# A change to a kernel

A Trainium2 kernel in raw Bass. Each change is traced through the code before it is run; then its result is given, and at the end why.

## The inputs

The reference program's inputs, by name, type and shape:

~~~text
x: float32 [8, 256, 512]
ctx_2048: float32 [8, 256, 512]
L0_attn_Wq: float32 [512, 512]
L0_attn_Wk: float32 [512, 128]
L0_attn_Wv: float32 [512, 128]
L0_attn_Wo: float32 [512, 512]
L0_xattn_Wq: float32 [512, 512]
L0_xattn_bq: float32 [512]
L0_xattn_Wk: float32 [512, 512]
L0_xattn_bk: float32 [512]
L0_xattn_Wv: float32 [512, 512]
L0_xattn_bv: float32 [512]
L0_xattn_Wo: float32 [512, 512]
L0_xattn_bo: float32 [512]
L0_ffn_gate_weight: float32 [64, 512]
L0_ffn_inv_mapping: int32 [8, 8]
L0_ffn_mask_up_W: float32 [8, 512, 8]
L0_ffn_gate_W: float32 [8, 352, 512]
L0_ffn_gate_qa: float32 [8, 8, 8, 512]
L0_ffn_gate_qb: float32 [8, 8, 352, 8]
L0_ffn_gate_scale: float32 [8, 352]
L0_ffn_up_W: float32 [8, 352, 512]
L0_ffn_up_qa: float32 [8, 8, 8, 512]
L0_ffn_up_qb: float32 [8, 8, 352, 8]
L0_ffn_up_scale: float32 [8, 352]
L0_ffn_down_W: float32 [8, 512, 352]
L0_ffn_down_qa: float32 [8, 8, 8, 352]
L0_ffn_down_qb: float32 [8, 8, 512, 8]
L0_ffn_down_scale: float32 [8, 512]
L0_ffn_sh_gate_W: float32 [704, 512]
L0_ffn_sh_up_W: float32 [704, 512]
L0_ffn_sh_down_W: float32 [512, 704]
~~~

## The kernel

This version passes the check below. Parts that the changes do not touch are left out, as marked.

~~~python
from contextlib import ExitStack
import concourse.bass as bass
from concourse import mybir
ALU = mybir.AluOpType
ACT = mybir.ActivationFunctionType
F32, F32R = mybir.dt.float32, mybir.dt.float32r
AX_X = mybir.AxisListType.X
P = 128
B, S, D = 8, 256, 512
T = B * S
NT = T // P
KC = D // P
TB = 512
NB = T // TB
F, K8, R8, I = 8, 8, 8, 352
# ... lines 16 to 22 left out
KV, G, HD = 4, 4, 32
NEG = -1e30
NH = KV * G
# ... lines 26 to 38 left out
        self.eng, self.sem, self.per, self.turn, self.n = eng, sem, per, turn, 0
# ... lines 40 to 54 left out
        self.done = 0
    def split(self, loads, sync=None, gpsimd=None):
        nc, before = self.nc, self.done
# ... lines 58 to 82 left out
def attention(nc, splitter, A, ident, bo, x2T, xtok):
    with ExitStack() as ctx:
        def sb(name, shape, dt=F32):
            return ctx.enter_context(nc.sbuf_tensor(name, shape, dt))
        def sem(name):
            return ctx.enter_context(nc.semaphore(name))
# ... lines 89 to 101 left out
        PT = sb("PT", [P, 2, KV, 3 * P])
        OH, OL = sb("OH", [P, G, S], F32R), sb("OL", [P, G, S], F32R)
        nm, sums, rinv = (sb(n, [P, 2, 8]) for n in ("nm", "sums", "rinv"))
# ... lines 105 to 110 left out
        consts, const_r, past = sem("consts"), sem("const_r"), sem("past")
# ... lines 112 to 114 left out
        t_done, pt_act, pt_dve, o_done, oh_rdy, ol_rdy = (sem(n) for n in ("t_done", "pt_act", "pt_dve", "o_done", "oh_rdy", "ol_rdy"))
# ... lines 116 to 126 left out
        def constants(pool):
            nc.gpsimd.memset(mask_f[:], 0.0).then_inc(consts, 1)
            nc.gpsimd.memset(half[:], -0.5).then_inc(consts, 1)
            nc.gpsimd.memset(KH[:].bitcast(F32), 0.0).then_inc(consts, 1)
            nc.gpsimd.memset(KL[:].bitcast(F32), 0.0).then_inc(consts, 1)
            pool.wait_ge(consts, 1)
            nc.gpsimd.affine_select(out=mask_f[:, :, 0:P], in_=mask_f[:, :, 0:P], compare_op=ALU.is_ge, fill=NEG,
                                    base=0, pattern=[[0, KV], [-1, P]], channel_multiplier=1).then_inc(consts, 1)
            nc.gpsimd.affine_select(out=mask_f[:, 0:2, P:P + S], in_=mask_f[:, 0:2, P:P + S], compare_op=ALU.is_ge, fill=NEG,
                                    base=P, pattern=[[0, 2], [-1, S]], channel_multiplier=1).then_inc(consts, 1)
# ... lines 137 to 174 left out
        def _(act):
# ... lines 176 to 180 left out
            def k_high(b):
                act.wait_ge(proj_done, NPJ * b + 1)
                after(act, s_done, U * G * b)
                for kv in range(KV):
                    rows = slice(HD * kv, HD * kv + HD)
                    done = copy(KH[rows, kv, :], s_ps[0][rows, 0:S])
# ... lines 187 to 193 left out
            def exps(b, g):
                u = g % 2
                for unit, kvs in enumerate(((0, 1, 2, 3), (0, 1), (2, 3))):
                    act.wait_ge(max_rdy, U * (G * b + g) + unit + 1)
                    for kv in kvs:
                        n = kv if unit == 0 else 4 + kv
                        probs, keys = (p0, P) if unit == 0 else (p1, S)
                        at = (kv - kvs[0]) * keys
                        done = nc.scalar.activation(probs[:, u, kv, :], s_ps[unit][:, at:at + keys], ACT.Exp,
                                                    bias=nm[:, u, n:n + 1], accum_out=sums[:, u, n:n + 1])
                    done.then_inc(exp_done, 1)
            def pt_copy(b, g):
                act.wait_ge(t_done, G * b + g + 1)
                copy(PT[:, g % 2, :, 0:P], t_ps[0][:])
                copy(PT[:, g % 2, :, 2 * P:3 * P], t_ps[2][:]).then_inc(pt_act, 1)
            def o_copy(b, g):
                act.wait_ge(o_done, G * b + g + 1)
                copy(OH[:, g, :], j_ps[g % 2][:, 0:S]).then_inc(oh_rdy, 1)
# ... lines 212 to 216 left out
            act.wait_ge(consts, 6)
# ... lines 218 to 255 left out
        def _(dve):
            sub = lambda out, a, b: nc.vector.tensor_tensor(out, a, b, ALU.subtract)
            def split_x(b):
                dve.wait_ge(xh_rdy, b + 1)
                sub(XL[:], xT[:], XH[:].bitcast(F32)).then_inc(xl_rdy, 1)
            def k_low(b):
                dve.wait_ge(hi_rdy, (G + 1) * b + 1)
                for kv in range(KV):
                    rows = slice(HD * kv, HD * kv + HD)
                    done = sub(KL[rows, kv, :], s_ps[0][rows, 0:S], KH[rows, kv, :].bitcast(F32))
# ... lines 266 to 280 left out
            def pt_copy(b, g):
                dve.wait_ge(t_done, G * b + g + 1)
                nc.vector.tensor_copy(PT[:, g % 2, :, P:2 * P], t_ps[1][:]).then_inc(pt_dve, 1)
            def o_low(b, g):
                dve.wait_ge(oh_rdy, G * b + g + 1)
                sub(OL[:, g, :], j_ps[g % 2][:, 0:S], OH[:, g, :].bitcast(F32)).then_inc(ol_rdy, 1)
# ... lines 287 to 355 left out
        def _(pe):
            mm = nc.tensor.matmul
            def three(out, wh, wl, xh, xl, first, last):
                mm(out, wh, xh, start=first, stop=False)
                mm(out, wh, xl, start=False, stop=False)
                return mm(out, wl, xh, start=False, stop=last)
# ... lines 362 to 367 left out
            def queries(b, g):
# ... lines 369 to 372 left out
                for k in range(KC):
                    c = slice(g * P, (g + 1) * P)
                    done = three(s_ps[(g + 1) % 3][:, 0:S], WQH[:, k, c], WQL[:, k, c], XH[:, k, :], XL[:, k, :], k == 0, k == KC - 1)
                done.then_inc(proj_done, 1)
            def vals(b):
                after(pe, r_rdy, 2 * b - 1)
                for i in range(2):
                    for k in range(KC):
                        done = mm(j_ps[0][:, i * P:(i + 1) * P], xT[:, k, i * P:(i + 1) * P], wv[:, k, :],
                                  start=(k == 0), stop=(k == KC - 1), skip_group_check=True)
                done.then_inc(proj_done, 1)
            def scores(b, g):
                for unit, i, kv, keys, m in ((0, 0, slice(0, 4), slice(0, P), mask0), (1, 1, slice(0, 2), slice(0, S), mask1),
                                             (2, 1, slice(2, 4), slice(0, S), mask1)):
# ... lines 387 to 390 left out
                    q = slice(i * P, (i + 1) * P)
                    out = s_ps[unit][:].rearrange("p (v s) -> p v s", v=4 if unit == 0 else 2)
                    three(out, QH[:, g, q], QL[:, g, q], KH[:, kv, keys], KL[:, kv, keys], True, False)
                    mm(out, identR[:], m[:], start=False, stop=True).then_inc(s_done, 1)
# ... lines 395 to 403 left out
                    nc.tensor.transpose(t_ps[1][:, kv, :], p1[:, u, kv, 0:P], ident[:])
                    done = nc.tensor.transpose(t_ps[2][:, kv, :], p1[:, u, kv, P:S], ident[:])
                done.then_inc(t_done, 1)
            def values(b, g):
                u = g % 2
                pe.wait_ge(pt_act, G * b + g + 1)
                pe.wait_ge(pt_dve, G * b + g + 1)
                if g == 0:
                    pe.wait_ge(v_rdy, b + 1)
                if g < 2:
                    after(pe, r_rdy, 2 * b)
                else:
                    pe.wait_ge(ol_rdy, G * b + g - 1)
                for kv in range(KV):
                    mm(j_ps[g % 2][HD * kv:HD * kv + HD, 0:S], V[:, 0, HD * kv:HD * kv + HD], PT[:, u, kv, 0:S],
                       start=True, stop=False)
                for kv in range(KV):
                    done = mm(j_ps[g % 2][HD * kv:HD * kv + HD, P:S], V[:, 1, HD * kv:HD * kv + HD], PT[:, u, kv, S:S + P],
                              start=False, stop=True)
                done.then_inc(o_done, 1)
            def outputs(b):
                for i in range(2):
                    for g in range(G):
                        t = slice(i * P, (i + 1) * P)
                        if i == 0:
                            pe.wait_ge(ol_rdy, G * b + g + 1)
                        done = three(j_ps[i][:], OH[:, g, t], OL[:, g, t], WOH[:, g, :], WOL[:, g, :], g == 0, g == G - 1)
                    done.then_inc(wo_done, 1)
            def turn_rows(b):
                pe.wait_ge(pt_act, G * (b + 1))
                pe.wait_ge(pt_dve, G * (b + 1))
                for i in range(2):
                    pe.wait_ge(xs_rdy, 2 * b + i + 1)
                    for c in range(KC):
                        done = nc.tensor.transpose(t_ps[i][:, c, :], xs[:, i, c * P:(c + 1) * P], ident[:])
                    done.then_inc(xt_done, 1)
            pe.wait_ge(l_w, 32)
            pe.wait_ge(const_r, 3)
            keys(0)
            for g in range(G):
                queries(0, g)
            def batch(b, first, last):
                scores(b, 0)
                if not first:
                    turn_rows(b - 1)
                scores(b, 1)
                vals(b)
                turn(b, 0)
                scores(b, 2)
                values(b, 0)
                turn(b, 1)
                scores(b, 3)
                values(b, 1)
                turn(b, 2)
                if last:
                    values(b, 2)
                    turn(b, 3)
                    values(b, 3)
                else:
                    keys(b + 1)
                    values(b, 2)
                    queries(b + 1, 0)
                    queries(b + 1, 1)
                    turn(b, 3)
                    queries(b + 1, 2)
                    queries(b + 1, 3)
                    values(b, 3)
                outputs(b)
                if last:
                    turn_rows(b)
            over_batches(pe, batch)
def cross(nc, splitter, A, ident, x2T, xtok):
    with ExitStack() as ctx:
        def sb(name, shape, dt=F32):
            return ctx.enter_context(nc.sbuf_tensor(name, shape, dt))
        def sem(name):
            return ctx.enter_context(nc.semaphore(name))
        WH = [sb(f"xW{n}H", [P, KC, D], F32R) for n in "qkv"]
        WL = [sb(f"xW{n}L", [P, KC, D], F32R) for n in "qkv"]
        WOH, WOL = sb("xWoH", [P, KC, D], F32R), sb("xWoL", [P, KC, D], F32R)
# ... lines 484 to 490 stand in the diff
                sp.dma_start(qk_bias[32 * g:32 * g + 32, :, :], A["xbqk"]).then_inc(l_b, 16)
            sp.dma_start(v_bias[:], A["xbv"].partition_broadcast(P)).then_inc(l_b, 16)
            sp.dma_start(c_raw[:], A["cT"][:, :, 0:S]).then_inc(l_c, 16)
# ... lines 494 to 501 stand in the diff
                    nc.gpsimd.affine_select(out=part, in_=part, compare_op=ALU.is_ge, fill=NEG, base=(15, -16)[u],
                                            pattern=[[0, 8], [0, NH]], channel_multiplier=(-1, 1)[u]).then_inc(consts, 1)
        splitter.split([(A["xw" + "qkv"[n]], WH[n][:], WL[n][:]) for n in (1, 2, 0)] + [(A["xwo"], WOH[:], WOL[:])],
                       first_loads, constants)
        CH, CL = sb("xCH", [P, KC, S], F32R), sb("xCL", [P, KC, S], F32R)
        XH, XL = sb("xXH", [P, KC, S], F32R), sb("xXL", [P, KC, S], F32R)
        OH, OL = sb("xOH", [P, 2, KC, P], F32R), sb("xOL", [P, 2, KC, P], F32R)
        TQ, TK = (sb(f"t{n}", [P, 2, NH, 32]) for n in "qk")
        VR, VT = sb("vr", [P, 2, NH, HD]), sb("xVT", [P, 32, HD])
        pr = sb("pr", [P, 4, 8, 32])
        top, sums, rinv = (sb("x" + n, [P, 4, 8]) for n in ("top", "sums", "rinv"))
        xs = sb("xxs", [P, 2, D])
        st, mv, ve, rstd = sb("xst", [P, 2, 6]), sb("xmv", [P, 2, 2]), sb("xve", [P, 2]), sb("xrstd", [P, 2])
        so_ps = ctx.enter_context(nc.psum_tensor("so_ps", [P, 4, 512], F32))
        j_ps = [ctx.enter_context(nc.psum_tensor(f"xj_ps{i}", [P, 512], F32)) for i in range(3)]
        t_ps = ctx.enter_context(nc.psum_tensor("xt_ps", [P, 4, P], F32))
        scores_of = so_ps[:, :, 0:S].rearrange("p k (m g) -> p k m g", g=32)
        past = sem("x_past")
        ch_rdy, cl_rdy, xh_rdy, xl_rdy = sem("x_ch"), sem("x_cl"), sem("x_xh"), sem("x_xl")
        proj_done, kt_rdy, vr_rdy, qt_rdy = sem("x_proj"), sem("x_kt"), sem("x_vr"), sem("x_qt")
        kb_rdy, vb_rdy, qb_rdy = sem("x_kb"), sem("x_vb"), sem("x_qb")
        s_done, max_rdy, sub_rdy, exp_done, sum_rdy, rinv_rdy, norm_rdy = (
            sem("x_" + n) for n in ("s_done", "max_rdy", "sub_rdy", "exp_done", "sum_rdy", "rinv_rdy", "norm_rdy"))
        vt_rdy, pb_rdy, o_done, oh_rdy, ol_rdy = (sem("x_" + n) for n in ("vt_rdy", "pb_rdy", "o_done", "oh_rdy", "ol_rdy"))
        wo_done, r_rdy, ve_rdy, rstd_rdy, xs_rdy, xt_done, xt_rdy, xtok_rdy = (
            sem("x_" + n) for n in ("wo_done", "r_rdy", "ve_rdy", "rstd_rdy", "xs_rdy", "xt_done", "xt_rdy", "xtok_rdy"))
        dve_steps = sem("x_dve_steps")
        NPJ = 3 * 2
        def over_pipeline(eng, body):
            body(0, True, False)
            with eng.Fori(1, B - 2) as b:
                body(b, False, False)
            body(B - 2, False, False)
            body(B - 1, False, True)
        def ahead(b, n):
            return not isinstance(b, int) or b + n < B
        block = ctx.enter_context(nc.Block())
        @block.sync
        def _(sp):
            def context(b):
                sp.wait_ge(cl_rdy, b)
                alone(sp, past)
                sp.dma_start(c_raw[:], A["cT"][:, :, bass.ds(b * S, S)]).then_inc(l_c, 16)
            context(1)
            context(2)
            with sp.Fori(1, B - 2) as b:
                context(b + 2)
        @block.gpsimd
        def _(pool):
            add = lambda out, a, b: nc.gpsimd.tensor_tensor(out, a, b, ALU.add)
            def keys_biased(b, s):
                pool.wait_ge(kt_rdy, 2 * b + s + 1)
                add(TK[:, s], TK[:, s], qk_bias[:, 1, :].unsqueeze(2).to_broadcast([P, NH, 32])).then_inc(kb_rdy, 1)
            def queries_biased(b, s):
                pool.wait_ge(qt_rdy, 2 * b + s + 1)
                add(TQ[:, s], TQ[:, s], qk_bias[:, 0, :].unsqueeze(2).to_broadcast([P, NH, 32])).then_inc(qb_rdy, 1)
            def values_biased(b, s):
                pool.wait_ge(vr_rdy, 2 * b + s + 1)
                add(VR[:, s].rearrange("p h d -> p (h d)"), VR[:, s].rearrange("p h d -> p (h d)"), v_bias[:]).then_inc(vb_rdy, 1)
            def divide(b, w):
                pool.wait_ge(rinv_rdy, 2 * b + w + 1)
                part = slice(2 * w, 2 * w + 2)
                nc.gpsimd.tensor_tensor(pr[:, part], pr[:, part], rinv[:, part].unsqueeze(3).to_broadcast([P, 2, 8, 32]),
                                        ALU.mult).then_inc(norm_rdy, 1)
            def deviation(b, i):
                pool.wait_ge(ve_rdy, 2 * b + i + 1)
                nc.gpsimd.tensor_tensor(rstd[:, i:i + 1], ve[:, i:i + 1], half[:, i:i + 1], ALU.pow).then_inc(rstd_rdy, 1)
            def rows_out(b, i):
                pool.wait_ge(xs_rdy, 2 * b + i + 1)
                alone(pool, past)
                nc.gpsimd.tensor_copy(xtok[:, bass.ds(2 * b + i, 1), :], xs[:, i:i + 1, :]).then_inc(xtok_rdy, 1)
            pool.wait_ge(l_b, 80)
            for s in range(2):
                keys_biased(0, s)
            for s in range(2):
                values_biased(0, s)
            for s in range(2):
                queries_biased(0, s)
            def batch(b, first, last):
                if not first:
                    deviation(b - 1, 0)
                    deviation(b - 1, 1)
                divide(b, 0)
                divide(b, 1)
                if not last:
                    keys_biased(b + 1, 0)
                    keys_biased(b + 1, 1)
                if not first:
                    rows_out(b - 1, 0)
                    rows_out(b - 1, 1)
                if not last:
                    values_biased(b + 1, 0)
                    values_biased(b + 1, 1)
                    queries_biased(b + 1, 0)
                    queries_biased(b + 1, 1)
                if last:
                    deviation(b, 0)
                    deviation(b, 1)
                    rows_out(b, 0)
                    rows_out(b, 1)
            over_batches(pool, batch)
        @block.scalar
        def _(act):
            copy = lambda out, src: nc.scalar.activation(out, src, ACT.Copy)
            def context_high(b):
                act.wait_ge(l_c, 16 * (b + 1))
                after(act, proj_done, NPJ * (b - 1) + 4)
                copy(CH[:], c_raw[:]).then_inc(ch_rdy, 1)
            def x_high(b):
                after(act, proj_done, NPJ * b)
                if not isinstance(b, int):
                    alone(act, past)
                copy(XH[:], x2T[:, :, bass.ds(b * S, S)]).then_inc(xh_rdy, 1)
            def values_out(b, s):
                act.wait_ge(proj_done, NPJ * b + 2 + s + 1)
                after(act, vt_rdy, b)
                copy(VR[:, s].rearrange("p h d -> p (h d)"), j_ps[(2 + s) % 3][:]).then_inc(vr_rdy, 1)
            def exps(b, w):
                act.wait_ge(sub_rdy, 2 * b + w + 1)
                nc.scalar.activation(pr[:, 2 * w:2 * w + 2], pr[:, 2 * w:2 * w + 2], ACT.Exp).then_inc(exp_done, 1)
            def o_high(b, s):
                act.wait_ge(o_done, b + 1)
                after(act, wo_done, 2 * (b - 1) + s + 1)
                copy(OH[:, s].rearrange("p c (g k m) -> p k (c g) m", g=4, k=4),
                     so_ps[:, :, S + P * s:S + P * s + P].rearrange("p k (x m) -> p k x m", m=8)).then_inc(oh_rdy, 1)
            def features_out(b, i):
# ... lines 628 to 634 stand in the diff
            x_high(0)
            values_out(0, 0)
            values_out(0, 1)
            context_high(1)
            x_high(1)
            def batch(b, first, last):
                exps(b, 0)
                exps(b, 1)
                if not first:
                    if ahead(b, 1):
                        values_out(b + 1, 0)
                    features_out(b - 1, 0)
                    if ahead(b, 1):
                        values_out(b + 1, 1)
                    features_out(b - 1, 1)
                else:
                    values_out(b + 1, 0)
                    values_out(b + 1, 1)
                if ahead(b, 2):
                    context_high(b + 2)
                o_high(b, 0)
                o_high(b, 1)
                if ahead(b, 2):
                    x_high(b + 2)
                if last:
                    features_out(b, 0)
                    features_out(b, 1)
            over_pipeline(act, batch)
        @block.vector
        def _(dve):
            sub = lambda out, a, b: nc.vector.tensor_tensor(out, a, b, ALU.subtract)
            def context_low(b):
                dve.wait_ge(ch_rdy, b + 1)
                sub(CL[:], c_raw[:], CH[:].bitcast(F32)).then_inc(cl_rdy, 1)
            def x_low(b):
                dve.wait_ge(xh_rdy, b + 1)
                if not isinstance(b, int):
                    alone(dve, past)
                sub(XL[:], x2T[:, :, bass.ds(b * S, S)], XH[:].bitcast(F32)).then_inc(xl_rdy, 1)
            def keys_turned(b, s):
                dve.wait_ge(proj_done, NPJ * b + s + 1)
                after(dve, s_done, b)
                nc.vector.transpose(TK[:, s], j_ps[s][:].rearrange("p (h d) -> p h d", h=NH)).then_inc(kt_rdy, 1)
            def queries_turned(b, s):
                dve.wait_ge(proj_done, NPJ * b + 4 + s + 1)
                after(dve, s_done, b)
                nc.vector.transpose(TQ[:, s], j_ps[(4 + s) % 3][:].rearrange("p (h d) -> p h d", h=NH)).then_inc(qt_rdy, 1)
            def values_turned(b):
                dve.wait_ge(vb_rdy, 2 * (b + 1))
                after(dve, o_done, b)
                nc.vector.transpose(VT[:].rearrange("p t d -> p d t"), VR[:].rearrange("p s h d -> p d (s h)")).then_inc(vt_rdy, 1)
            def less_maxima(b, w):
                part = slice(2 * w, 2 * w + 2)
                dve.wait_ge(s_done, b + 1)
                nc.vector.tensor_reduce(top[:, part], scores_of[:, part], AX_X, ALU.max).then_inc(max_rdy, 1)
                dve.wait_ge(max_rdy, 2 * b + w + 1)
                sub(pr[:, part], scores_of[:, part], top[:, part].unsqueeze(3).to_broadcast([P, 2, 8, 32])).then_inc(sub_rdy, 1)
            def reciprocals(b, w):
                part = slice(2 * w, 2 * w + 2)
                dve.wait_ge(exp_done, 2 * b + w + 1)
                nc.vector.tensor_reduce(sums[:, part], pr[:, part], AX_X, ALU.add).then_inc(sum_rdy, 1)
                dve.wait_ge(sum_rdy, 2 * b + w + 1)
# ... lines 697 to 707 stand in the diff
                    so_ps[:, :, S + P * s:S + P * s + P].rearrange("p k (x m) -> p k x m", m=8),
                    OH[:, s].bitcast(F32).rearrange("p c (g k m) -> p k (c g) m", g=4, k=4)).then_inc(ol_rdy, 1)
            def residual(b, i, own):
                dve.wait_ge(wo_done, 2 * b + i + 1)
                after(dve, xt_done, 2 * (b - 1) + i + 1)
                after(dve, xtok_rdy, 2 * (b - 1) + i + 1)
                nc.vector.tensor_tensor(xs[:, i:i + 1, :], j_ps[i][:].unsqueeze(1), xtok[:, bass.ds(2 * b + i, 1), :],
                                        ALU.add).then_inc(r_rdy, 1)
                dve.wait_ge(r_rdy, 2 * b + i + 1)
                own.did(nc.vector.bn_stats(st[:, i, :], xs[:, i, :]))
                own.settle()
                alone(dve, past)
                own.did(nc.vector.bn_aggr(mv[:, i, :], st[:, i, :]))
                own.settle()
                nc.vector.tensor_scalar(ve[:, i:i + 1], mv[:, i, 1:2], EPS, None, ALU.add).then_inc(ve_rdy, 1)
            def norm_out(b, i):
                dve.wait_ge(rstd_rdy, 2 * b + i + 1)
                nc.vector.tensor_scalar(xs[:, i, :], xs[:, i, :], mv[:, i, 0:1], rstd[:, i:i + 1],
                                        ALU.subtract, ALU.mult).then_inc(xs_rdy, 1)
            context_low(0)
            x_low(0)
            keys_turned(0, 0)
            keys_turned(0, 1)
            context_low(1)
            queries_turned(0, 0)
            queries_turned(0, 1)
            values_turned(0)
            x_low(1)
            def batch(b, first, last):
                own = Steps(dve, dve_steps, 4, b)
                less_maxima(b, 0)
                less_maxima(b, 1)
                if ahead(b, 1):
                    keys_turned(b + 1, 0)
                reciprocals(b, 0)
                reciprocals(b, 1)
                if not first:
                    norm_out(b - 1, 0)
                    norm_out(b - 1, 1)
                if ahead(b, 1):
                    keys_turned(b + 1, 1)
                probs_turned(b, 0)
                probs_turned(b, 1)
                if ahead(b, 2):
                    context_low(b + 2)
                o_low(b, 0)
                o_low(b, 1)
                if ahead(b, 1):
                    queries_turned(b + 1, 0)
                    values_turned(b + 1)
                    queries_turned(b + 1, 1)
                if ahead(b, 2):
                    x_low(b + 2)
                residual(b, 0, own)
                residual(b, 1, own)
                own.close()
                if last:
                    norm_out(b, 0)
                    norm_out(b, 1)
            over_pipeline(dve, batch)
        @block.tensor
        def _(pe):
            mm = nc.tensor.matmul
            def three(out, wh, wl, xh, xl, first, last):
                mm(out, wh, xh, start=first, stop=False)
                mm(out, wh, xl, start=False, stop=False)
                return mm(out, wl, xh, start=False, stop=last)
            def project(b, n):
                rank, s = n // 2, n % 2
                if n == 0:
                    pe.wait_ge(cl_rdy, b + 1)
                if n == 4:
                    pe.wait_ge(xl_rdy, b + 1)
                if n < 2:
                    after(pe, r_rdy, 2 * (b - 2) + n + 1)
                elif n == 2:
                    after(pe, qt_rdy, 2 * b)
                elif n < 5:
                    pe.wait_ge(kt_rdy, 2 * b + n - 2)
                else:
                    pe.wait_ge(vr_rdy, 2 * b + 1)
                w = (1, 2, 0)[rank]
                xh, xl = (XH, XL) if rank == 2 else (CH, CL)
                t = slice(s * P, (s + 1) * P)
                for k in range(KC):
                    done = three(j_ps[n % 3][:], xh[:, k, t], xl[:, k, t], WH[w][:, k, :], WL[w][:, k, :], k == 0, k == KC - 1)
                done.then_inc(proj_done, 1)
            def scores(b):
                after(pe, sub_rdy, 2 * b)
                for k in range(4):
                    mm(so_ps[:, k, 0:S], identR[:], apart[:].rearrange("p m u h -> p (m u h)"), start=True, stop=False,
                       skip_group_check=True)
                pe.wait_ge(kb_rdy, 2 * (b + 1))
                pe.wait_ge(qb_rdy, 2 * (b + 1))
                alone(pe, past)
                for m in range(8):
                    for n in range(4):
                        for g in range(4):
                            k, rows = (n + g) % 4, slice(32 * g, 32 * g + 32)
                            done = mm(so_ps[rows, k, 32 * m:32 * m + 32], TQ[rows, :, :, 8 * k + m].rearrange("p s h -> p (s h)"),
                                      TK[rows, :, :, 8 * k + m].rearrange("p s h -> p (s h)"), start=False, stop=True,
                                      skip_group_check=True)
                done.then_inc(s_done, 1)
            def values(b):
                pe.wait_ge(vt_rdy, b + 1)
# ... lines 813 to 825 stand in the diff
                if projected:
                    pe.wait_ge((vr_rdy, qt_rdy)[i], 2 * (b + 1) + 2 - i)
                else:
                    after(pe, r_rdy, 2 * (b - 1) + i + 1)
                for k in range(KC):
                    done = three(j_ps[i][:], OH[:, i, k, :], OL[:, i, k, :], WOH[:, k, :], WOL[:, k, :], k == 0, k == KC - 1)
                done.then_inc(wo_done, 1)
            def turn_rows(b, i):
                pe.wait_ge(xs_rdy, 2 * b + i + 1)
                after(pe, xt_rdy, 2 * b + i)
                for c in range(KC):
                    done = nc.tensor.transpose(t_ps[:, c, :], xs[:, i, c * P:(c + 1) * P], ident[:])
                done.then_inc(xt_done, 1)
            pe.wait_ge(const_r, 2)
            for n in range(NPJ):
                project(0, n)
            def batch(b, first, last):
                scores(b)
                if not last:
                    project(b + 1, 0)
                    project(b + 1, 1)
                    project(b + 1, 2)
                if not first:
                    turn_rows(b - 1, 0)
                if not last:
                    project(b + 1, 3)
                if not first:
                    turn_rows(b - 1, 1)
                values(b)
                if not last:
                    project(b + 1, 4)
                    project(b + 1, 5)
                outputs(b, 0, not last)
                outputs(b, 1, not last)
                if last:
                    turn_rows(b, 0)
                    turn_rows(b, 1)
            over_batches(pe, batch)
class Landing:
    def __init__(self, nc, ctx, A):
        self.nc, self.A = nc, A
        self.gu = [ctx.enter_context(nc.sbuf_tensor(f"gu_raw{j}", [P, KC, 2, M], F32)) for j, M in enumerate(ITILES)]
        self.dw = ctx.enter_context(nc.sbuf_tensor("dw_raw", [P, NI, D], F32))
        self.l_gu = [ctx.enter_context(nc.semaphore(f"l_gu{j}")) for j in range(NI)]
        self.l_dw = ctx.enter_context(nc.semaphore("l_dw"))
    def load_gu(self, sp, e, j):
        at, M = KC * 2 * P * j, ITILES[j]
        sp.dma_start(self.gu[j][:].rearrange("p k s m -> p (k s m)"),
                     self.A["gu"][e, :, at:at + KC * 2 * M]).then_inc(self.l_gu[j], 16)
    def load_dw(self, sp, e):
        dw = self.A["dw"]
        sp.dma_start(self.dw[:, 0:NI - 1, :], dw[e, 0:(NI - 1) * P, :].rearrange("(j p) n -> p j n", p=P)).then_inc(self.l_dw, 16)
        sp.dma_start(self.dw[0:ITILES[-1], NI - 1, :], dw[e, (NI - 1) * P:I, :]).then_inc(self.l_dw, 16)
    def load_first(self, sp):
        for j in range(NI):
            self.load_gu(sp, 0, j)
        self.load_dw(sp, 0)
def experts(nc, A, landing, ident, x2T, xtok, scal, soft_f, soft_hl):
    F32, F32R = mybir.dt.float32, mybir.dt.float32r
    with ExitStack() as ctx:
        def sb(name, shape, dt=F32):
            return ctx.enter_context(nc.sbuf_tensor(name, shape, dt))
        def sem(name):
            return ctx.enter_context(nc.semaphore(name))
        MUS = sb("MUS", [72, D], F32R)
        QAH, QAL = sb("QAH", [P, KC, P], F32R), sb("QAL", [P, KC, P], F32R)
        GUH = [sb(f"GUH{j}", [P, KC, 2, M], F32R) for j, M in enumerate(ITILES)]
        GUL = [sb(f"GUL{j}", [P, KC, 2, M], F32R) for j, M in enumerate(ITILES)]
        DWH, DWL = sb("DWH", [P, NI, D], F32R), sb("DWL", [P, NI, D], F32R)
        mu_raw, qa_raw = sb("mu_raw", [72, D]), sb("qa_raw", [P, KC, P])
        gu_raw, dw_raw, l_gu, l_dw = landing.gu, landing.dw, landing.l_gu, landing.l_dw
        qb_raw, qb_scale = sb("qb_raw", [P, 2, I]), sb("qb_scale", [P, 2, I])
        qd_raw = sb("qd_raw", [P, NI, KR])
        db_raw, db_scale = sb("db_raw", [P, D]), sb("db_scale", [P, D])
        XH, XL = sb("XH", [P, KC, TB], F32R), sb("XL", [P, KC, TB], F32R)
        xe = sb("xe", [P, 2, TB])
        HH, HL = sb("HH", [P, NI, TB], F32R), sb("HL", [P, NI, TB], F32R)
        h = sb("h", [P, 2, TB])
        sg = sb("sg", [P, 2, TB])
        wrep = sb("wrep", [P, 2, TB])
# ... lines 906 to 909 left out
        with ExitStack() as router:
            def rt(name, shape, dt=F32):
                return router.enter_context(nc.sbuf_tensor(name, shape, dt))
# ... lines 913 to 961 left out
        def _(sp):
# ... lines 963 to 989 left out
            def store_soft(h):
                toks = slice(h * 2 * TB, (h + 1) * 2 * TB)
# ... lines 992 to 1185 left out
        def _(dve):
            sub = lambda out, a, b: nc.vector.tensor_tensor(out, a, b, ALU.subtract)
            def gu_split(e, j):
                dve.wait_ge(gu_hi, NI * e + j + 1)
                sub(GUL[j][:], gu_raw[j][:], GUH[j][:].bitcast(F32)).then_inc(w_gu, 1)
            def dw_split(e):
                dve.wait_ge(dw_hi, e + 1)
                sub(DWL[:, 0:NI - 1, :], dw_raw[:, 0:NI - 1, :], DWH[:, 0:NI - 1, :].bitcast(F32))
                M = ITILES[-1]
                sub(DWL[0:M, NI - 1, :], dw_raw[0:M, NI - 1, :], DWH[0:M, NI - 1, :].bitcast(F32)).then_inc(w_dw, 1)
# ... lines 1196 to 1212 left out
            def less_maximum(h):
                dve.wait_ge(tok_rdy, 2 * h + 2)
                do(nc.vector.reduce_max(col[:, :, 0:1], sc[:, h], AX_X))
                sub(ex[:, h], sc[:, h], col[:, :, 0:1].to_broadcast([P, HN, E])).then_inc(ex_rdy, 1)
# ... lines 1217 to 1224 left out
            def picked(h):
# ... lines 1226 to 1229 left out
                sub(ex[:, h], ext[:, :, 0:E], rest[:, :, 0:E]).then_inc(wd_rdy, 1)
            by_expert = lambda t: t.rearrange("p n (f k) -> p n f k", k=K8)
            cols = lambda c: c[:].unsqueeze(3).to_broadcast([P, HN, F, K8])
            def shares(h):
# ... lines 1234 to 1241 left out
                sub(by_expert(ex[:, h]), by_expert(ex[:, h]), cols(col)).then_inc(z_rdy, 1)
# ... lines 1243 to 1247 left out
            def soft_low(h, b):
                dve.wait_ge(sh_rdy, 2 * h + b + 1)
                dve.wait_ge(sT_rdy, 2 * h + b + 1)
                sub(soft_l[:, b, :], tT[:, b, :], soft_h[:, b, :].bitcast(F32)).then_inc(sl_rdy, 1)
# ... lines 1252 to 1280 left out
            for k in range(KC):
                dve.wait_ge(xh_rdy, k + 1)
                sub(XL[:, k, :], x2T[:, k, 0:TB], XH[:, k, :].bitcast(F32)).then_inc(xl_rdy, 1)
            dve.wait_ge(gate_hi, 1)
            sub(GL[:], g_raw[:], GH[:].bitcast(F32)).then_inc(gate_lo, 1)
# ... lines 1286 to 1302 left out
            def body(e, routed, nxt):
# ... lines 1304 to 1307 left out
                for tb in range(NB):
# ... lines 1309 to 1311 left out
                    if turn and nxt:
                        dve.wait_ge(lr_hi, hi + 1)
                        sub(MUS[64:72, :], mu_raw[64:72, :], MUS[64:72, :].bitcast(F32)).then_inc(w_mu, 1)
                    if routed:
# ... lines 1316 to 1320 left out
                        sub(G2[KR:P, :], low[0:KR, :], G2[0:KR, :].bitcast(F32)).then_inc(gu2_rdy, 1)
                        dve.wait_ge(gu2_hi, 2 * n + 2)
                        sub(U2[0:KR, :], low[KR:P, :], U2[KR:P, :].bitcast(F32)).then_inc(gu2_rdy, 1)
                    if turn and nxt:
                        dve.wait_ge(lr_hi, hi + 2)
                        sub(QAL[:], qa_raw[:], QAH[:].bitcast(F32)).then_inc(w_qa, 1)
                    for j, M in enumerate(ITILES):
# ... lines 1328 to 1331 left out
                        sub(HL[0:M, j, :], h[0:M, b, :], HH[0:M, j, :].bitcast(F32)).then_inc(hl_rdy, 1)
# ... lines 1333 to 1349 left out
                    def next_low(k):
                        if more:
                            dve.wait_ge(xh_rdy, KC * sm + k + 1)
                            src = xe[:, k % 2, :] if mixed else x2T[:, k, t:t + TB]
                            sub(XL[:, k, :], src, XH[:, k, :].bitcast(F32)).then_inc(xl_rdy, 1)
# ... lines 1355 to 1366 left out
                    if routed:
# ... lines 1368 to 1372 left out
                        sub(D2[KR:P, :], low[0:KR, :], D2[0:KR, :].bitcast(F32)).then_inc(d2_rdy, 1)
# ... lines 1374 to 1384 left out
                    if turn and nxt:
                        dve.wait_ge(lr_hi, hi + 3)
                        sub(QBL[:], qb_raw[:], QBH[:].bitcast(F32)).then_inc(w_qb, 1)
                    if turn:
                        gu_split(e + 1, NI - 1)
                    if turn and nxt:
                        M = ITILES[-1]
                        dve.wait_ge(lr_hi, hi + 4)
                        sub(QD[:, 0:NI - 1, KR:P], qd_raw[:, 0:NI - 1, :], QD[:, 0:NI - 1, 0:KR].bitcast(F32))
                        sub(QD[0:M, NI - 1, KR:P], qd_raw[0:M, NI - 1, :], QD[0:M, NI - 1, 0:KR].bitcast(F32)).then_inc(w_qd, 1)
                    if turn:
                        dw_split(e + 1)
                        if nxt:
                            dve.wait_ge(lr_hi, hi + 5)
                            sub(DBX[0:KR, :], db_raw[0:KR, :], DBH[0:KR, :].bitcast(F32)).then_inc(w_db, 1)
            over_experts(dve, body)
        @block.tensor
        def _(pe):
            mm = nc.tensor.matmul
            def three(out, wh, wl, xh, xl, first, last):
                mm(out, wh, xh, start=first, stop=False)
                mm(out, wh, xl, start=False, stop=False)
                return mm(out, wl, xh, start=False, stop=last)
            def logits(tb):
# ... lines 1409 to 1414 left out
                for k in range(KC):
                    for n, (w, x) in enumerate(((GH, XH), (GH, XL), (GL, XH), (GL, XL))):
                        last = mm(qa_ps[0:E, :], w[:, k, :], x[:, k, :], start=(k == 0 and n == 0), stop=(k == KC - 1 and n == 3))
# ... lines 1418 to 1437 left out
            def mapped(h):
# ... lines 1439 to 1443 left out
                for i in range(HN):
                    last = mm(qd_ps[:, i * E:(i + 1) * E], tT[:, i // 4, i % 4 * P:(i % 4 + 1) * P], sel[:], start=True, stop=True)
# ... lines 1446 to 1471 left out
            def XE(f, tb, at, k):
# ... lines 1473 to 1475 left out
                mm(pair[slot(at, 1 + k // 2)][k % 2][:], MUS[:, k * P:(k + 1) * P], ws[:, tb % 2, :],
                   start=True, stop=True).then_inc(xe_done, 1)
            def body(e, routed, nxt):
                f = e - 2
                for tb in range(NB):
# ... lines 1481 to 1496 left out
                    for j, M in enumerate(ITILES):
# ... lines 1498 to 1506 left out
                        if routed:
# ... lines 1508 to 1510 left out
                            cols = slice(j * P, j * P + M)
                            for c, S2 in ((0, G2), (1, U2)):
                                mm(pair[b][c][0:M, :], QBH[:, c, cols], S2[:], start=False, stop=False)
                                last = mm(pair[b][c][0:M, :], QBL[:, c, cols], S2[:], start=False, stop=True)
                        last.then_inc(gu_done, 1)
                    def down(i, js, first=False, stop=False):
                        out = rows_ps(i, routed)[:]
                        t = slice(i * P, (i + 1) * P)
# ... lines 1519 to 1528 left out
                    def down_low(i):
                        out = rows_ps(i, routed)[:]
                        t = slice(i * P, (i + 1) * P)
                        mm(out, D2[:, t], DBH[:], start=False, stop=False)
                        mm(out, D3[:, t], DBX[:], start=False, stop=True).then_inc(y_done, 1)
# ... lines 1534 to 1547 left out
                    if routed:
# ... lines 1549 to 1552 left out
                        for j, M in enumerate(ITILES):
                            pe.wait_ge(hl_rdy, NI * s + j + 1)
                            mm(qd_ps[:], QD[0:M, j, :], HH[0:M, j, :], start=j == 0, stop=False)
                            last = mm(qd_ps[:], QD[0:M, j, :], HL[0:M, j, :], start=False, stop=j == NI - 1)
# ... lines 1557 to 1599 left out
def lay_out(inputs):
# ... lines 1601 to 1605 left out
    out = {
# ... lines 1607 to 1613 left out
        "xbqk": np.stack([a["L0_xattn_b" + n].reshape(NH, HD) for n in "qk"]).transpose(2, 0, 1),
# ... lines 1615 to 1644 left out
~~~

## The check

Each version is built for the chip and then run in the instruction-level simulator with its race detector on. The run must end, and the outputs must be finite and agree with the reference within bounds. A version can fail by a data race, a semaphore race, a deadlock, NaN or inf, wrong values, a read of memory that it has not written, or a refusal by the build. The simulator fills memory that was never written with NaN and refuses most reads of bytes that still belong to an earlier tile.

## Change 1, to the kernel above

~~~diff
--- before.py
+++ after.py
@@ -484,7 +484,7 @@
         c_raw, half = sb("c_raw", [P, KC, S]), sb("xhalf", [P, 2])
         qk_bias, v_bias = sb("qk_bias", [P, 2, NH]), sb("v_bias", [P, D])
         apart_f, apart, identR = sb("apart_f", [P, 8, 2, NH]), sb("apart", [P, 8, 2, NH], F32R), sb("xidentR", [P, P], F32R)
-        PB = sb("pb", [P, 32, 4, 2 * NH])
+        PT = sb("pt", [P, 32, 2 * NH])
         l_c, l_b, consts, const_r = sem("l_c"), sem("l_b"), sem("x_consts"), sem("x_const_r")
         def first_loads(sp):
             for g in range(4):
@@ -494,8 +494,7 @@
         def constants(pool):
             nc.gpsimd.memset(half[:], -0.5).then_inc(consts, 1)
             nc.gpsimd.memset(apart_f[:], 0.0).then_inc(consts, 1)
-            nc.gpsimd.memset(PB[:], 0.0).then_inc(consts, 1)
-            pool.wait_ge(consts, 3)
+            pool.wait_ge(consts, 2)
             for r in range(0, P, 32):
                 for u in range(2):
                     part = apart_f[r:r + 32, :, u, :]
@@ -628,7 +627,7 @@
                 act.wait_ge(xt_done, 2 * b + i + 1)
                 alone(act, past)
                 copy(x2T[:, :, bass.ds(b * S + i * P, P)], t_ps[:]).then_inc(xt_rdy, 1)
-            act.wait_ge(consts, 11)
+            act.wait_ge(consts, 10)
             copy(apart[:], apart_f[:]).then_inc(const_r, 1)
             copy(identR[:], ident[:]).then_inc(const_r, 1)
             context_high(0)
@@ -697,11 +696,8 @@
                 nc.vector.reciprocal(rinv[:, part], sums[:, part]).then_inc(rinv_rdy, 1)
             def probs_turned(b, w):
                 dve.wait_ge(norm_rdy, 2 * b + w + 1)
-                for g in range(4):
-                    rows = slice(32 * g, 32 * g + 32)
-                    done = nc.vector.transpose(PB[rows, 16 * w:16 * w + 16, g, :],
-                                               pr[rows, 2 * w:2 * w + 2].rearrange("p k m h -> p (k m) h"))
-                done.then_inc(pb_rdy, 1)
+                nc.vector.transpose(PT[:, 16 * w:16 * w + 16, :],
+                                    pr[:, 2 * w:2 * w + 2].rearrange("p k m h -> p (k m) h")).then_inc(pb_rdy, 1)
             def o_low(b, s):
                 dve.wait_ge(oh_rdy, 2 * (b + 1))
                 sub(OL[:, s].rearrange("p c (g k m) -> p k (c g) m", g=4, k=4),
@@ -813,13 +809,15 @@
                 after(pe, ol_rdy, 2 * b)
                 pe.wait_ge(pb_rdy, 2 * (b + 1))
                 alone(pe, past)
-                for k in range(4):
-                    for m in range(8):
-                        t = 8 * k + m
+                for m in range(8):
+                    for n in range(4):
                         for j in range(4):
-                            out = so_ps[32 * j:32 * j + 32, k, S:2 * S].rearrange("p (x m) -> p x m", m=8)[:, :, m]
-                            probs = PB[:, t].rearrange("p g (x j) -> p x g j", j=4)[:, :, :, j]
-                            done = mm(out, VT[:, t, :], probs, start=True, stop=True, skip_group_check=True)
+                            for g in range(4):
+                                k, rows = (n + g) % 4, slice(32 * g, 32 * g + 32)
+                                t = 8 * k + m
+                                out = so_ps[32 * j:32 * j + 32, k, S:2 * S].rearrange("p (x g m) -> p x g m", g=4, m=8)[:, :, g, m]
+                                done = mm(out, VT[rows, t, :], PT[rows, t, :].rearrange("p (x j) -> p x j", j=4)[:, :, j],
+                                          start=True, stop=True, skip_group_check=True)
                 done.then_inc(o_done, 1)
             def outputs(b, i, projected):
                 pe.wait_ge(ol_rdy, 2 * b + i + 1)
~~~

### Trace

1. The hunks in order.
   - Allocation: `PB` [P, 32, 4, 32] fp32 (16384 bytes per partition) becomes `PT` [P, 32, 32] fp32 (4096 bytes), named "pt".
   - `constants`: the memset of `PB` with its `consts` increment goes, and `pool.wait_ge(consts, 3)` becomes 2.
   - ScalarE: `act.wait_ge(consts, 11)` becomes 10.
   - `probs_turned`: four 32-partition transposes per `w` become one of 128 partitions, which carries the `pb_rdy` increment.
   - `values`: 128 matmuls with K=128, N=32 become 512 with K=32, N=8, over row groups g and column groups j, into `so_ps` columns S to 2S of bank `k = (n + g) % 4`.

2. Allocation. The footprint falls by 12288 bytes per partition, so no space sum is needed. `PB` was used in the memset, in `probs_turned` and in `values`; all three hunks drop it. `PT` in `attention` is a Python local of that function and its tensor is named "PT", not "pt". Nothing refers to a missing name.

3. The `consts` count. The increments are now `half` (1) and `apart_f` (1), then the select loop: r takes 0, 32, 64, 96 and u takes 0, 1, so 8. The total is 10.
   - `pool.wait_ge(consts, 2)` can be met only by both memsets, since each select sits after it in the pool stream. The selects therefore read a finished `apart_f`.
   - `half` is read in `deviation`, also on the pool, behind that same wait.
   - `act.wait_ge(consts, 10)` needs every increment. The old count was 3 + 8 = 11, so both constants moved by exactly one. Reachable and unambiguous.

4. Does removal of the zero fill expose unwritten bytes? `PB` needed zeros because each matmul contracted 128 partitions while only block g held data for rows 32g. In `PT`, w=0 writes t 0 to 15 and w=1 writes t 16 to 31, on all partitions and all 32 columns. `pe.wait_ge(pb_rdy, 2 * (b + 1))` needs both increments of batch b. For b=0 that is 2, for b=3 it is 8, for b=7 it is 16. Every byte that PE reads is written under the new name first.

5. The wide transpose. Out is `PT[:, 16w:16w+16, :]`, shape [128, 16, 32]; in is `pr[:, 2w:2w+2]` viewed as [128, 16, 32]. Question: does a 128-partition transpose keep each block in its own quadrant, or exchange blocks? The Trainium skill's VectorE page states that the transpose works on independent 32×32 blocks. The code settles the position: `keys_turned` transposes a [128, 16, 32] view into `TK`, and `scores` then uses `TK[rows]` for row group g with `qk_bias` repeated at `32 * g`, so the head dimension lies inside every quadrant. Hence PT[32g + key, t, i] = pr[32g + i, t, key]. The four old calls gave the same values in PB[rows, t, g, :]. Both operands are SBUF fp32, with one tensor input.

6. Index algebra in `values`.
   - Old out: column x'·8 + m, with x' in 0..31 matched to moving order (x, g), so x' = 4x + g and the column is 32x + 8g + m.
   - New out: "(x g m)" with g=4, m=8 and 256 columns gives x=8, at 32x + 8g + m. They agree.
   - Moving operand: 32 columns split as x=8, j=4, picking j, the old selection within block g.
   - Contraction: the old sum over 128 partitions kept only rows 32g to 32g+31, the rest being times zero. The new one sums just those rows, with `VT[rows, t, :]` as weights.
   - For first trip m=0, n=0, j=0: g=0..3 give k=0,1,2,3 and t=0,8,16,24. For middle trip m=3, n=2: k=2,3,0,1 and t=19,27,3,11. For last m=7, n=3: k=3,0,1,2 and t=31,7,15,23.
   - For each g, n sweeps k over all four values, so every (k, m, j, g) occurs once: 8·4·4·4 = 512. All 32 × 8 columns of each bank half and all four quadrants are written, as `o_high` and `o_low` read them.

7. Operand legality. Stationary and moving operands both start at 32g and the output at 32j; the skill's TensorE page allows a 32×32 tile at (32i, 32j), with row from the SBUF start and column from the PSUM start. M is HD=32 and N is 8, one bank, fp32. `scores` already runs fp32 32×32 tiles at all four row starts, though only the diagonal ones; the off-diagonal tiles are covered by the same rule, which includes 4×4 packing.

8. Accumulate flags. Each output element receives exactly one matmul, with `start=True`. The skill's PSUM page says such a matmul clears bits, not data, over the bank and written quadrants. Groups of different g share bank and quadrant at disjoint columns across trips, but none later adds to its partial sum, so a cleared bit loses nothing. The scores in columns 0 to S are complete (earlier on PE), and the next `scores` begins with `start=True` through `identR`.

9. Row tiles in one bank. The PSUM page warns that different row tiles must not write one bank at the same time, and that collisions in one bank × quadrant raise an error.
   - Inside one (m, n, j) the four row tiles use four different banks.
   - Across j, row tile g stays on bank (n + g) % 4, so a bank has one row tile for 16 issues.
   - At n to n+1, row tile 0 enters bank n+1 at quadrant 0. Row tile 1 last wrote that bank three issues earlier, at quadrant 3. Its last write to quadrant 0 of that bank came at j=0, g=1 of trip n, position 1 of 16; the new write is position 16, so 15 issues apart.
   - `scores` has the same three-issue change of row tile per bank, in different quadrants. Same-quadrant reuse by another row tile is new here. Each matmul streams only 8 columns, row groups repeat every fourth issue, and the TensorE page says matmuls start and end in program order. Simultaneous writes are not shown, but no semaphore separates the two, so a little doubt stays.

10. Reuse and completion. `done` is the last matmul (m=7, n=3, j=3, g=3); in-order completion makes one `o_done` increment cover all 512. Overwriting `PT` in batch b+1 on VectorE follows `values_turned(b + 1)`, which waits with `after(dve, o_done, b + 1)`. Overwriting `VT` has the same guard. `values` still waits on `vt_rdy`, `ol_rdy` and `pb_rdy`, and the order of batches is untouched, so no wait cycle appears. `pb_rdy` still rises twice a batch, now from an instruction covering all four quadrants.

11. Weighing. Counts, shapes, indices, coverage and reuse all close. The riskiest new access is the write of several row tiles into one `so_ps` bank and quadrant without a semaphore; `k, rows = (n + g) % 4, slice(32 * g, 32 * g + 32)` keeps neighbouring row tiles in different banks, with 15 issues between same-quadrant writes. If anything fails it would be a PSUM bank conflict there. The forecast is a pass.

Verdict before the run: it passes the check (chance of passing: 85 in 100).

### Result

The version failed with a data race.

~~~text
PsumBankConflict: PSUM bank conflict (core 0): PE WRITE(so_ps) and the earlier PE WRITE(so_ps) both use PSUM bank 1, partitions 0-31, and nothing orders them: the earlier instruction is PE instruction #2078 and engine PE is only synchronized with PE instructions through #2052. PSUM collision: two Tensor Engine matmuls from different row tiles (stationary operands at SBUF partitions 32 and 0, tiling mode 32x32) write the same PSUM bank quadrant (partitions 0-31 and 0-31) without ordering. The PE array runs different row tiles of one tiling mode concurrently; on trn2 this is NRT error 1004 (PSUM_COLLISION) at 4 or more fp32 columns per matmul and silently wrong sums at 1-2 columns.
Prior Instruction I-2933 :  PE Matmult out=[dt.float32@so_ps_set+776:[[2048, 32], [32, 8]]] in=[dt.float32@pt_set+33024:[[1024, 32], [4, 8]], dt.float32@xVT_set+33024:[[1024, 32], [1, 32]]] start_tensor_calc=True stop_tensor_calc=True tile_size=(32, 32) tile_position=(32, 0) 
Current Instruction I-2948 :  PE Matmult out=[dt.float32@so_ps_set+768:[[2048, 32], [32, 8]]] in=[dt.float32@pt_set+256:[[1024, 32], [4, 8]], dt.float32@xVT_set+256:[[1024, 32], [1, 32]]] start_tensor_calc=True stop_tensor_calc=True tile_size=(32, 32) tile_position=(0, 0) 
~~~

## Trying a fix

Step 9 found this fault. PE #2078 (I-2933, tile_position (32, 0), offset 776) is its row tile 1 write of trip n=0; I-2948 (tile_position (0, 0), offset 768) is row tile 0 at n=1, both in `so_ps` bank 1, partitions 0-31. Indexing the bank by g separates them.

~~~diff
--- before.py
+++ after.py
@@ -622,6 +622,6 @@
                 act.wait_ge(o_done, b + 1)
                 after(act, wo_done, 2 * (b - 1) + s + 1)
-                copy(OH[:, s].rearrange("p c (g k m) -> p k (c g) m", g=4, k=4),
-                     so_ps[:, :, S + P * s:S + P * s + P].rearrange("p k (x m) -> p k x m", m=8)).then_inc(oh_rdy, 1)
+                copy(OH[:, s].rearrange("p c (g t) -> p g c t", g=4),
+                     so_ps[:, :, S + P * s:S + P * s + P].rearrange("p g (c t) -> p g c t", t=32)).then_inc(oh_rdy, 1)
             def features_out(b, i):
                 act.wait_ge(xt_done, 2 * b + i + 1)
@@ -701,7 +701,7 @@
             def o_low(b, s):
                 dve.wait_ge(oh_rdy, 2 * (b + 1))
-                sub(OL[:, s].rearrange("p c (g k m) -> p k (c g) m", g=4, k=4),
-                    so_ps[:, :, S + P * s:S + P * s + P].rearrange("p k (x m) -> p k x m", m=8),
-                    OH[:, s].bitcast(F32).rearrange("p c (g k m) -> p k (c g) m", g=4, k=4)).then_inc(ol_rdy, 1)
+                sub(OL[:, s].rearrange("p c (g t) -> p g c t", g=4),
+                    so_ps[:, :, S + P * s:S + P * s + P].rearrange("p g (c t) -> p g c t", t=32),
+                    OH[:, s].bitcast(F32).rearrange("p c (g t) -> p g c t", g=4)).then_inc(ol_rdy, 1)
             def residual(b, i, own):
                 dve.wait_ge(wo_done, 2 * b + i + 1)
@@ -816,5 +816,5 @@
                                 k, rows = (n + g) % 4, slice(32 * g, 32 * g + 32)
                                 t = 8 * k + m
-                                out = so_ps[32 * j:32 * j + 32, k, S:2 * S].rearrange("p (x g m) -> p x g m", g=4, m=8)[:, :, g, m]
+                                out = so_ps[32 * j:32 * j + 32, g, S:2 * S].rearrange("p (x t) -> p x t", t=32)[:, :, t]
                                 done = mm(out, VT[rows, t, :], PT[rows, t, :].rearrange("p (x j) -> p x j", j=4)[:, :, j],
                                           start=True, stop=True, skip_group_check=True)
~~~

Row tile g now writes only bank g, so no two row tiles of `values` share a bank. The value for c, g, t moves to bank g, column S + 128s + 32c + t; both readers carry it to the same place in `OH` and `OL`. Columns stay within 512 and counts are unchanged. `pb_rdy` and `ol_rdy` order `values` against `scores`. The remaining risk is a slip in the new views or a hidden second fault. Chance of passing: 90 in 100.

The patched version passed the check.

The run confirms that the check finds no conflict left and that values agree through the new views in `o_high` and `o_low`; the patched version was not run on a chip. The patch cures the fault: within `values`, row tile g writes bank g alone. No wait is added and the 512 small matmuls stay; only the bank rotation and column layout of the `values` output are given up. A semaphore wait on the last matmul of the preceding n trip, also where m advances, would be another cure.

## Why change 1 failed

The PSUM page gives the rule: two matmuls from different row tiles of one tiling mode may not write one bank × quadrant unless something orders them, and software has to supply that order.

Before the change `values` contracted all 128 partitions, so it had no row tiles. `scores` rotates banks too, but writes `so_ps[rows, k, ...]`, which keeps row tile g in quadrant g.

Whether 15 issues of spacing would still collide on a chip was not run and stays unclear.

The trace in hindsight. Step 9 reached the exact pair and then let it go: "Simultaneous writes are not shown, but no semaphore separates the two, so a little doubt stays." It counted the distance correctly and took it, with matmuls starting and ending in program order, for an ordering. The TensorE page's row-tiling section says tiles in different row groups overlap, and in-order starts and ends do not keep two matmuls apart in time. With no wait in the `values` loops after `pe.wait_ge(pb_rdy, 2 * (b + 1))`, the lines already settled it.

Step 9 also named what made `scores` different, "Same-quadrant reuse by another row tile is new here", but drew no verdict from it. Step 11 repeated the error by closing the risk with the bank rotation, which only spaces the writes. The index algebra of step 6 held: the patched version keeps its stationary and moving operands and passes.

To carry over. When matmuls of one tiling mode use several row tiles, list for each PSUM bank × quadrant every row tile that writes it; if there are two or more, look for a wait that orders their writes, since issue distance does not order them.
